# First-round transposed activations move from two buffers to five, with a finer first transpose and reordered setup work on PE, ACT and DVE

A Trainium2 kernel in raw Bass, reviewed for correctness before it was run.

## The reference

~~~python
import numpy as np
import jax
import jax.numpy as jnp
def _softmax(x, axis=-1):
    return jax.nn.softmax(x, axis=axis)
def _gelu(x):
    return jax.nn.gelu(x, approximate=True)
def _silu(x):
    return jax.nn.silu(x)
def _sigmoid(x):
    return jax.nn.sigmoid(x)
def _layernorm(x, axis=-1, eps=1e-05):
    m = jnp.mean(x, axis=axis, keepdims=True)
    v = jnp.var(x, axis=axis, keepdims=True)
    return (x - m) / jnp.sqrt(v + eps)
def _scatter_add(tgt, idx, src, axis=0):
    return tgt.at[idx].add(src)
def _segment_sum(src, seg, n):
    return jax.ops.segment_sum(src, seg, n)
kernel_name = 'mk_macaron_d1_jaxref_r4_055775'
def setup_inputs(seed: int=0):
    np.random.seed(seed)
    _w = jnp.asarray
    def _L0_attn_setup():
        import jax, jax.numpy as jnp
        import numpy as np
        D_MODEL = 256
        D_STATE = 16
        D_CONV = 4
        EXPAND = 2
        D_INNER = D_MODEL * EXPAND
        B_SZ = 2
        SEQ = 1024
        key = jax.random.key(seed)
        ks = jax.random.split(key, 11)
        rn = lambda i, shape, scale=1.0: jax.random.normal(ks[i], shape, jnp.float32) * scale
        return {'x': rn(0, (B_SZ, SEQ, D_MODEL)), 'W_in': rn(1, (D_MODEL, D_INNER), D_MODEL ** (-0.5)), 'b_in': rn(2, (D_INNER,), 0.01), 'conv_w': rn(3, (D_INNER, 1, D_CONV), 0.1), 'conv_b': rn(4, (D_INNER,), 0.01), 'A': rn(5, (D_STATE, D_STATE), 0.1), 'Bp': rn(6, (D_STATE,)), 'Cp': rn(7, (D_STATE,)), 'Dp': rn(8, (1,)), 'W_out': rn(9, (D_INNER, D_MODEL), D_INNER ** (-0.5)), 'b_out': rn(10, (D_MODEL,), 0.01)}
    _L0_attn_in = _L0_attn_setup()
    def _L0_ffn_setup():
        import jax, jax.numpy as jnp
        import numpy as np
        B, S, H, F, E = (1, 512, 256, 512, 8)
        def _swiglu(x, wg, wu, wd):
            return jax.nn.silu(x @ wg.T) * (x @ wu.T) @ wd.T
        key = jax.random.key(seed)
        ks = jax.random.split(key, 8)
        sc = 1.0 / np.sqrt(H)
        scf = 1.0 / np.sqrt(F)
        return {'hidden_states': jax.random.normal(ks[0], (B, S, H), jnp.float32), 'gate_w': jax.random.normal(ks[1], (E, H), jnp.float32) * sc, 'shared_gate': jax.random.normal(ks[2], (F, H), jnp.float32) * sc, 'shared_up': jax.random.normal(ks[3], (F, H), jnp.float32) * sc, 'shared_down': jax.random.normal(ks[4], (H, F), jnp.float32) * scf, 'r_gate': jax.random.normal(ks[5], (E, F, H), jnp.float32) * sc, 'r_up': jax.random.normal(ks[6], (E, F, H), jnp.float32) * sc, 'r_down': jax.random.normal(ks[7], (E, H, F), jnp.float32) * scf}
    _L0_ffn_in = _L0_ffn_setup()
    _d = {'L0_attn_x': _L0_attn_in['x'], 'L0_attn_W_in': _L0_attn_in['W_in'], 'L0_attn_b_in': _L0_attn_in['b_in'], 'L0_attn_conv_w': _L0_attn_in['conv_w'], 'L0_attn_conv_b': _L0_attn_in['conv_b'], 'L0_attn_A': _L0_attn_in['A'], 'L0_attn_Bp': _L0_attn_in['Bp'], 'L0_attn_Cp': _L0_attn_in['Cp'], 'L0_attn_Dp': _L0_attn_in['Dp'], 'L0_attn_W_out': _L0_attn_in['W_out'], 'L0_attn_b_out': _L0_attn_in['b_out'], 'L0_ffn_gate_w': _L0_ffn_in['gate_w'], 'L0_ffn_shared_gate': _L0_ffn_in['shared_gate'], 'L0_ffn_shared_up': _L0_ffn_in['shared_up'], 'L0_ffn_shared_down': _L0_ffn_in['shared_down'], 'L0_ffn_r_gate': _L0_ffn_in['r_gate'], 'L0_ffn_r_up': _L0_ffn_in['r_up'], 'L0_ffn_r_down': _L0_ffn_in['r_down']}
    _x0 = _d['L0_attn_x']
    _d['L0_attn_x'] = jax.random.normal(jax.random.fold_in(jax.random.key(seed), 1), (2, 2048, 256), dtype=_x0.dtype)
    del _x0
    return _d
def reference(L0_attn_x, L0_attn_W_in, L0_attn_b_in, L0_attn_conv_w, L0_attn_conv_b, L0_attn_A, L0_attn_Bp, L0_attn_Cp, L0_attn_Dp, L0_attn_W_out, L0_attn_b_out, L0_ffn_gate_w, L0_ffn_shared_gate, L0_ffn_shared_up, L0_ffn_shared_down, L0_ffn_r_gate, L0_ffn_r_up, L0_ffn_r_down):
    def _L0_attn_ref(x, W_in, b_in, conv_w, conv_b, A, Bp, Cp, Dp, W_out, b_out):
        import jax, jax.numpy as jnp
        import numpy as np
        D_MODEL = 256
        D_STATE = 16
        D_CONV = 4
        EXPAND = 2
        D_INNER = D_MODEL * EXPAND
        B_SZ = 2
        SEQ = 1024
        Bsz, S, _ = x.shape
        d_inner = W_in.shape[1]
        u = x @ W_in + b_in
        u = u.transpose(0, 2, 1)
        u = jax.lax.conv_general_dilated(u, conv_w, window_strides=(1,), padding=[(D_CONV - 1, 0)], dimension_numbers=('NCH', 'OIH', 'NCH'), feature_group_count=d_inner) + conv_b[None, :, None]
        u = u.transpose(0, 2, 1)
        At = jnp.tanh(A)
        def step(h, u_t):
            h = jnp.einsum('ij,bdj->bdi', At, h) + u_t[..., None] * Bp
            y = jnp.einsum('j,bdj->bd', Cp, h) + Dp[0] * u_t
            return (h, y)
        h0 = jnp.zeros((Bsz, d_inner, Bp.shape[0]), x.dtype)
        _, ys = jax.lax.scan(step, h0, u.transpose(1, 0, 2))
        y = jax.nn.silu(ys.transpose(1, 0, 2))
        return y @ W_out + b_out
    def _L0_ffn_ref(hidden_states, gate_w, shared_gate, shared_up, shared_down, r_gate, r_up, r_down):
        import jax, jax.numpy as jnp
        import numpy as np
        B, S, H, F, E = (1, 512, 256, 512, 8)
        def _swiglu(x, wg, wu, wd):
            return jax.nn.silu(x @ wg.T) * (x @ wu.T) @ wd.T
        b, s, h = hidden_states.shape
        x = hidden_states.reshape(-1, h)
        shared_out = _swiglu(x, shared_gate, shared_up, shared_down)
        logits = x @ gate_w.T
        top_id = jnp.argmax(logits, axis=-1)
        score = jax.nn.sigmoid(jnp.max(logits, axis=-1))
        xs = x * score[:, None]
        def body(acc, ws):
            wg, wu, wd, e = ws
            xe = jnp.where((top_id == e)[:, None], xs, 0.0)
            return (acc + _swiglu(xe, wg, wu, wd), None)
        acc0 = jnp.zeros_like(x)
        routed_out, _ = jax.lax.scan(body, acc0, (r_gate, r_up, r_down, jnp.arange(E)))
        return (shared_out + routed_out).reshape(b, s, h)
    x = L0_attn_x
    x = x + 0.5 * _L0_ffn_ref(_layernorm(x, axis=-1), L0_ffn_gate_w, L0_ffn_shared_gate, L0_ffn_shared_up, L0_ffn_shared_down, L0_ffn_r_gate, L0_ffn_r_up, L0_ffn_r_down)
    x = x + _L0_attn_ref(_layernorm(x, axis=-1), L0_attn_W_in, L0_attn_b_in, L0_attn_conv_w, L0_attn_conv_b, L0_attn_A, L0_attn_Bp, L0_attn_Cp, L0_attn_Dp, L0_attn_W_out, L0_attn_b_out)
    x = x + 0.5 * _L0_ffn_ref(_layernorm(x, axis=-1), L0_ffn_gate_w, L0_ffn_shared_gate, L0_ffn_shared_up, L0_ffn_shared_down, L0_ffn_r_gate, L0_ffn_r_up, L0_ffn_r_down)
    return x
_drawn_inputs = setup_inputs
def setup_inputs(seed=0):
    import zlib
    import numpy as np
    out = dict(_drawn_inputs(seed))
    spreads = {}
    factors = {'L0_attn_b_in': 5.005, 'L0_attn_b_out': 4.562}
    for name, (base, spread) in spreads.items():
        noise = np.random.default_rng([zlib.crc32(name.encode()), seed]).standard_normal(out[name].shape)
        drawn = base * np.exp(spread * noise) if base else spread * noise
        out[name] = jnp.asarray(drawn.astype(out[name].dtype))
    for name, factor in factors.items():
        out[name] = (out[name] * factor).astype(out[name].dtype)
    return out
~~~

## The kernel before

This version passed the check below.

Parts that the change does not touch are left out, as marked.

~~~python
from contextlib import ExitStack
import concourse.bass as bass
from concourse import mybir
F32 = mybir.dt.float32
F32R = mybir.dt.float32r
BF16 = mybir.dt.bfloat16
I32 = mybir.dt.int32
ALU = mybir.AluOpType
ACT = mybir.ActivationFunctionType
AX = mybir.AxisListType
P = 128
LN_EPS = 1e-5
def build(nc, x, w_routed, w_shared, gate_w, w_in, w_out, vecs, b_in, b_out, ssm_a, ssm_bc, ssm_d, out):
    T, H = x.shape
    E, _, W = w_routed.shape
    C = w_in.shape[2]
    N = ssm_a.shape[0]
    KB = H // P
    FB = W // (2 * KB * P + H)
    F = FB * P
    CB = C // P
    GT = 4
    GN = GT * P
    NT = T // P
    NG = NT // GT
    NB = 2
    GB = NG // NB
    NH = NG // 2
    NS = NT + E - 1
    RING = 3
    ROW_RING = 5
    assert NS % RING == 0 and W == 2 * KB * F + FB * H and GT == CB == FB
    UP0, DN0 = KB * F, 2 * KB * F
    ZERO_STORES = -(-NS // (2 * GT))
    CH = 2 * P
    NC = GB * GN // CH
    FH = KB * P
    RG = 32
    xt = x.rearrange("(t p) h -> p t h", p=P)
    ot = out.rearrange("(t p) h -> p t h", p=P)
    xs_dram = nc.dram_tensor("xs_sorted", (NS * P, H), F32, kind="Internal").ap()
    ys_dram = nc.dram_tensor("ys_sorted", (NS * P, H), F32, kind="Internal").ap()
    xt_dram = nc.dram_tensor("xT_kept", (NG * P, KB * GN), F32, kind="Internal").ap()
# ... lines 44 to 46 left out
    k_dram = nc.dram_tensor("k_padded", (1, P + CH), F32, kind="Internal")
    s_dram = nc.dram_tensor("step_response", (NC, CH), F32, kind="Internal")
    with ExitStack() as ctx:
        def sb(name, shape, dt, stack=ctx):
            return stack.enter_context(nc.sbuf_tensor(name, shape, dt))
        def sem(name):
            return ctx.enter_context(nc.semaphore(name))
# ... lines 54 to 79 left out
        HH = sb("HH", [P, NB, FH], F32R)
# ... lines 81 to 114 left out
        PQ = sb("PQ", [N, 2, 2, N], F32)
        At = sb("At", [N, N], F32)
        VO = sb("VO", [N, 2, CH], F32)
        SS = sb("SS", [N, CH], F32)
        GS = sb("GS", [N, 1 + NC], F32)
        CP = sb("CP", [N, NC], F32)
        RS = sb("RS", [N, P], F32)
        QR = sb("QR", [N, P], F32)
        OQ = sb("OQ", [N, CH], F32)
        VR = sb("VR", [P, 2, P], F32)
        QF = sb("QF", [P, P], F32)
        ST = sb("ST", [NC, CH], F32)
        kpad = sb("kpad", [1, P + CH], F32)
        HV = sb("HV", [P, CH], F32)
        bo_f = sb("bo_f", [1, H], F32)
        bo_t = sb("bo_t", [1, H], F32)
        mv2 = sb("mv2", [P, NG, GT, 2], F32)
        sb("base_pad", [P, 88], F32)
        routed = ExitStack()
        wr_raw = sb("wr_raw", [P, W], F32, routed)
        wr_hi = sb("wr_hi", [P, 2, W], F32R, routed)
        wr_lo = sb("wr_lo", [P, 2, W], F32R, routed)
        routed.close()
        final = ExitStack()
        yr = sb("yr", [P, 6 * GT, H], F32, final)
        final.close()
        spare = ExitStack()
        sb("spare_pad", [P, 4 * W], F32, spare)
        more_rows = sb("more_rows", [P, 3 * GT, H], F32, spare)
        spare.close()
        early = ExitStack()
        sb("early_pad", [P, 3 * W], F32, early)
        zeros = sb("zeros", [P, 2 * GT, H], F32, early)
        xTf_odd = sb("xTf_odd", [P, KB, GN], F32, early)
        ws_raw = sb("ws_raw", [P, W], F32, early)
        early.close()
        raw = ExitStack()
        wio_raw = sb("wio_raw", [P, 2, KB * C], F32, raw)
        bi_f = sb("bi_f", [1, C], F32, raw)
        raw.close()
        over = ExitStack()
        v = sb("v", [P, 2, CB, GN], F32, over)
        win_hi = sb("win_hi", [P, KB, C], F32R, over)
        win_lo = sb("win_lo", [P, KB, C], F32R, over)
        wout_hi = sb("wout_hi", [P, CB, H], F32R, over)
        wout_lo = sb("wout_lo", [P, CB, H], F32R, over)
        xh = sb("xh", [P, GT, H], F32R, over)
# ... lines 162 to 165 left out
        def bank(name):
            return ctx.enter_context(nc.psum_tensor(name, [P, 512], F32))
        B = [bank(f"bank{i}") for i in range(8)]
        XT = B[0:2]
        LG = B[0]
        G2, U2, D2 = B[2:4], B[4:6], B[6:8]
        UB, ZB, OB, SB_ = B[2:4], B[4:6], B[6:8], B[1]
        PF = (B[0], G2[0])
        R1_LG = (D2[0],) * (FB + 1) + (G2[1], U2[1], G2[1])
        LAST_LG = D2[0]
# ... lines 176 to 255 left out
        s_xsl = [sem(f"xs_slot_loaded{j}") for j in range(RING)]
        s_mt = sem("m_xT_done")
        s_mxh = sem("m_xT_hi_done")
        s_mxl = sem("m_xT_lo_done")
        s_mg = sem("m_gate_done")
        s_mu = sem("m_up_done")
        s_msg = sem("m_silu_done")
        s_mh = sem("m_h_done")
        s_mth = sem("m_hT_done")
        s_mhh = sem("m_hT_hi_done")
        s_mhl = sem("m_hT_lo_done")
        s_ye = sem("m_y_copied")
        s_yst = [sem(f"y_stored{j}") for j in range(RING)]
        s_ga = [sem(f"gathered{g}") for g in range(NG)]
        s_fad = sem("gathered_rows_added")
        s_out = sem("out_stored")
        s_wio = sem("w_io_loaded")
        s_wioh = sem("w_io_hi_done")
        s_wiol = sem("w_io_lo_done")
        s_ainit = sem("attn_zeroed")
        s_csum = sem("w_in_columns_summed")
        s_wfix = sem("w_in_with_bias")
        s_step = sem("step_response_loaded")
        s_xa = sem("ln2_applied")
        s_xnh = sem("ln2_hi_done")
        s_xnl = sem("ln2_lo_done")
        s_zp = sem("mixed_done")
        s_zh = sem("mixed_hi_done")
        s_zl = sem("mixed_lo_done")
        s_stp = sem("state_done")
        s_hhh = sem("state_hi_done")
# ... lines 287 to 317 left out
        ORDER = ((0, 7, 1, 2, 4, 5, 6, 3), (6, 7, 0, 1, 2, 3, 4, 5))
        def group_of(n): return n % NB * GB + n // NB
        def n_of(g): return g % GB * NB + g // GB
        def half_groups(L, half): return ORDER[L][1:NH + 1] if half == 0 else ORDER[L][NH + 1:]
        def c_s(L, g): return L * NG + ORDER[L].index(g)
        def load_of(L, g): return ORDER[L].index(g) - 2
        def place_s(L, g): return load_of(L, g) % 2
        def loaded_s(L, g): return 16 * (3 * L + load_of(L, g) // 2 + 1)
        def t_r1(g): return g
        def t_ln3(n): return NG + n
        def t_s(L, g): return t_ln3(n_of(g)) if L else t_r1(g)
        def kept_part(place, kb):
            return xg[:, place, :, :].rearrange("p t h -> p (t h)")[:, kb * GN:(kb + 1) * GN]
        KEPT = (ORDER[0][2:], tuple(n_of(g) for g in ORDER[1][2:]))
        def stored(L, i): return 16 * (L * len([j for j in KEPT[0] if j % 2 == i % 2])
                                       + len([j for j in KEPT[L] if j % 2 == i % 2 and j <= i]))
        def xTf_r1(g): return (xTf, xTf_odd)[g % 2]
        def row_buffer(k):
            b = k % ROW_RING
            return rows[:, b * GT:(b + 1) * GT, :] if b < 2 else more_rows[:, (b - 2) * GT:(b - 1) * GT, :]
        def row_uses(L, k): return L * len(range(k % ROW_RING, NG, ROW_RING)) + k // ROW_RING
        ON_ACT = (1, 3, 4, 5)
        ON_DVE = (0, 2, 6, 7)
        def xn_ready(g):
            return (s_xna, ON_ACT.index(g) + 1) if g in ON_ACT else (s_xn, ON_DVE.index(g) + 1)
        def f_r1(g): return g
        def f_ln3(n): return NG + n
        def k_r1(g): return g
        LATE = half_groups(1, 1)
        PLAIN = (LATE[0], 0, LATE[1], 2, 1, LATE[2])
        GATHERED = (LATE[0], 0, 6, LATE[1], 2, 7, 1, LATE[2])
        ADDED = [{}, {1: PLAIN[0:1], 3: PLAIN[1:2]}, {0: PLAIN[2:3], 2: PLAIN[3:4], FB: PLAIN[4:5]}]
# ... lines 350 to 357 left out
        def _(pe):
            def setup_ssm(step):
                if step == 0:
                    pe.wait_ge(s_seta, 1)
# ... lines 362 to 395 left out
            def setup_toeplitz():
                pe.wait_ge(s_hank, 16)
                pe.wait_ge(s_flv, 2)
                pe.matmul(B[1][:, 0:CH], anti[:, :], HV[:, :], start=True, stop=True,
                          skip_group_check=True).then_inc(s_tzp, 1)
            def transposes(place, ready_sem, ready, cuts, copies, banks=XT):
                pe.wait_ge(ready_sem, ready)
                if not isinstance(cuts, int) or cuts > 0:
# ... lines 404 to 406 left out
                for kb in range(KB):
                    for t in range(GT):
                        mm = pe.transpose(banks[kb][:, t * P:(t + 1) * P],
                                          xg[:, place, t, kb * P:(kb + 1) * P], ident[:, :])
                    mm.then_inc(s_xt, 1)
            def logits(f, bank=LG):
                pe.wait_ge(s_xf, 2 * f + 2)
                xTf = xTf_r1(f) if f < NG else xTf_r1(0)
                for kb in range(KB):
                    for r in range(P // RG):
                        rs = slice(r * RG, (r + 1) * RG)
                        tokens = xTf[:, kb, :].rearrange("p (t q) -> p t q", t=GT)[:, :, rs]
                        mm = pe.matmul(bank[rs, 0:P], gw_f[:, kb, :], tokens, start=(kb == 0), stop=(kb == KB - 1),
                                       skip_group_check=True, tile_position=(0, r * RG))
                mm.then_inc(s_lg, 1)
            def prefix(L, o):
                pe.wait_ge(s_oh, L + 1)
# ... lines 424 to 427 left out
            def shared_gu(L, g, fb, between=None):
# ... lines 429 to 434 left out
                for o, c0, done in ((G2[fb % 2], 0, s_g), (U2[fb % 2], UP0, s_u)):
                    if done is s_u and between is not None:
                        between()
                    for kb in range(KB):
                        cs = slice(c0 + kb * F + fb * P, c0 + kb * F + (fb + 1) * P)
                        mm = mm3(pe, o[:, :], ws_hi[:, cs], ws_lo[:, cs], xT_hi[:, kb, :],
                                 xT_lo[:, kb, :], start=(kb == 0), stop=(kb == KB - 1))
                    mm.then_inc(done, 1)
            def shared_down(L, g, fb, tokens=range(GT)):
                n = c_s(L, g)
                pe.wait_ge(s_hl, 4 * n + fb + 1)
                for t in tokens:
# ... lines 447 to 451 left out
                    if fb == FB - 1 and t % 2 == 1:
                        mm.then_inc(s_d, 1)
            def shared(L, half):
                groups = half_groups(L, half)
# ... lines 456 to 500 left out
            MXT, MG, MU, MHT, MY = B[0], B[2], B[3], B[4], B[6]
            def m_transpose(L, s, j, use):
                pe.wait_ge(s_xsl[j], 16 * (L * (NS // RING) + use + 1))
                for kb in range(KB):
                    mm = pe.transpose(MXT[:, kb * P:(kb + 1) * P], rows[:, j, kb * P:(kb + 1) * P],
                                      ident[:, :])
                mm.then_inc(s_mt, 1)
            def m_gate_up(L, s, e, par):
                q = L * NS + s
                pe.wait_ge(s_wl, e + (L * E + 1))
                pe.wait_ge(s_mxl, q + 1)
                for o, c0, done in ((MG, 0, s_mg), (MU, UP0, s_mu)):
                    for kb in range(KB):
# ... lines 514 to 516 left out
                        mm = mm3(pe, o[:, :], xT_hi[:, kb, 0:P], xT_lo[:, kb, 0:P], wh, wl,
                                 start=(kb == 0), stop=(kb == KB - 1))
                    mm.then_inc(done, 1)
            def m_down(L, s, par):
                q = L * NS + s
                pe.wait_ge(s_mhl, q + 1)
                for fb in range(FB):
# ... lines 524 to 526 left out
                    mm = mm3(pe, MY[:, 0:H], hT_hi[:, fb, 0:P], hT_lo[:, fb, 0:P], wh, wl,
                             start=(fb == 0), stop=(fb == FB - 1))
                mm.then_inc(s_slot, 1)
            def m_transpose_h(L, s):
                pe.wait_ge(s_mh, L * NS + s + 1)
                for fb in range(FB):
                    mm = pe.transpose(MHT[:, fb * P:(fb + 1) * P], hf[:, 0, fb * P:(fb + 1) * P],
                                      ident[:, :])
                mm.then_inc(s_mth, 1)
            def expert_of(s):
                e = pe.value_load(slot_e[0:1, bass.ds(s, 1)], min_val=0, max_val=E - 1)
# ... lines 538 to 578 left out
            def mix_chunk(n, c, seen):
# ... lines 580 to 594 left out
                for kb in range(KB):
                    mm = pe.matmul(ZB[kb][:, c * CH:(c + 1) * CH], HH[:, b, kb * P:(kb + 1) * P], oo[:, :],
                                   start=False, stop=True, skip_group_check=True)
                    if c == 1:
                        mm.then_inc(s_zp, 1)
                if c == 0 and n > 0:
                    pe.wait_ge(s_hhl, 2 * n)
# ... lines 602 to 611 left out
            def w_in_part(n, cb):
# ... lines 613 to 617 left out
                for kb in range(KB):
                    mm = mm3(pe, UB[cb % 2][:, :], win_hi[:, kb, cs], win_lo[:, kb, cs], xT_hi[:, kb, :],
                             xT_lo[:, kb, :], start=(kb == 0), stop=(kb == KB - 1))
                mm.then_inc(s_um, 1)
            def b_out_part(n):
                if n == 0:
# ... lines 624 to 629 left out
            def w_out_part(n, cb):
                pe.wait_ge(s_yl, 4 * n + cb + 1)
                for t in range(GT):
# ... lines 633 to 635 left out
                    if cb == CB - 1 and t % 2 == 1:
                        mm.then_inc(s_o, 1)
                if cb < CB - 1:
                    mm.then_inc(s_oc, 1)
            def ln3_transposes(n, states, cuts=0):
                pe.wait_ge(s_hhl, states)
# ... lines 642 to 681 left out
                shared_gu(1, g, 0)
                ln3_transposes(NG - 2, 2 * NG, c_s(1, g) + 1)
                pe.wait_ge(s_lgc, f_ln3(NG - 2))
                shared_gu(1, g, 1)
                pe.wait_ge(s_x2, 2 * NG)
                logits(f_ln3(NG - 2), D2[1])
                shared_gu(1, g, 2, lambda: ln3_transposes(NG - 1, 2 * NG, c_s(1, g) + 1))
                logits(f_ln3(NG - 1), LAST_LG)
                shared_gu(1, g, 3)
                pe.wait_ge(s_sg, 4 * c_s(1, g) + 3)
                prefix(1, PF[1])
                pe.wait_ge(s_lgc, 2 * NG)
                for fb in range(FB):
                    shared_down(1, g, fb)
            pe.sem_inc(s_slot, 1)
            def r1_transposes(g):
                ready_sem, ready = xn_ready(g)
                transposes(g % 2, ready_sem, ready, min(g, 1), f_r1(g))
            def r1_logits(g):
                if g == 0:
                    pe.wait_ge(s_late, 16 * 4)
                    pe.wait_ge(s_gwz, 1)
                if 1 <= g < FB + 1:
                    pe.wait_ge(s_lgc, g)
                elif g == FB + 1:
                    pe.wait_ge(s_sg, FB)
                elif g == FB + 2:
                    pe.wait_ge(s_h, FB)
                elif g == FB + 3:
                    pe.wait_ge(s_lgc, g - 1)
                logits(f_r1(g), R1_LG[g])
            setup_ssm(0)
            setup_ssm(1)
            pe.wait_ge(s_const, 2)
            r1_transposes(0)
            pe.wait_ge(s_wsl, 1)
            shared_gu(0, 0, 0)
            r1_logits(0)
            setup_ssm(2)
            r1_transposes(1)
            shared_gu(0, 0, 1)
            r1_logits(1)
            r1_transposes(2)
            setup_ssm(3)
            setup_ssm(4)
            r1_logits(2)
            setup_ssm(5)
            r1_transposes(3)
            pe.wait_ge(s_wsl, 2)
            shared_gu(0, 0, 2)
            r1_logits(3)
            setup_ssm(6)
            r1_transposes(4)
            shared_gu(0, 0, 3)
            r1_logits(4)
            r1_transposes(5)
            setup_ssm(7)
            setup_ssm(8)
            r1_logits(5)
            r1_transposes(6)
            setup_ssm(9)
            setup_ssm(10)
            r1_logits(6)
            r1_transposes(7)
            pe.wait_ge(s_wsl, 3)
            pe.wait_ge(s_setv, 12)
            pe.wait_ge(s_lgc, FB + 1)
            shared_down(0, 0, 0)
            r1_logits(7)
            shared_down(0, 0, 1)
            shared_down(0, 0, 2)
            shared_down(0, 0, 3)
            shared(0, 0)
            routed_slots(0)
            shared(0, 1)
            attention()
# ... lines 758 to 762 left out
        def _(act):
            def hi(o, i):
                return act.activation(o, i, ACT.Copy)
            def xt_hi(m):
                for kb in range(KB):
                    act.wait_ge(s_xt, 2 * m + kb + 1)
                    hi(xT_hi[:, kb, :], XT[kb][:, :]).then_inc(s_xh, 1)
            def xt_kept_hi(L, g):
                p = place_s(L, g)
# ... lines 772 to 776 left out
                for kb in range(KB):
                    hi(xT_hi[:, kb, :], kept_part(p, kb)).then_inc(s_xh, 1)
            def xt_copy(m, dst=xTf, banks=XT):
                for kb in range(KB):
                    act.wait_ge(s_xt, 2 * m + kb + 1)
                    act.activation(dst[:, kb, :], banks[kb][:, :], ACT.Copy).then_inc(s_xf, 1)
            def s_silu(L, g, fb):
# ... lines 784 to 825 left out
            MXT, MG, MHT, MY = B[0], B[2], B[4], B[6]
# ... lines 827 to 854 left out
            def ln2_apply(n):
# ... lines 856 to 859 left out
                for t in range(GT):
                    ins = act.activation(xg[:, 0, t, :], acc[:, g * GT + t, :], ACT.Identity,
                                         bias=shift[:, p, t:t + 1], scale=rstd[:, p, t:t + 1])
                ins.then_inc(s_xa, 1)
            def ln2_hi(n):
                act.wait_ge(s_xa, n + 1)
                if n > 0:
                    act.wait_ge(s_stp, 2 * n)
                hi(xh[:, :, :], xg[:, 0, :, :]).then_inc(s_xnh, 1)
            def state_hi(n, c):
                act.wait_ge(s_stp, 2 * n + c + 1)
# ... lines 871 to 877 left out
            def ln3_apply(n):
                p = g = group_of(n)
                act.wait_ge(s_nb3, n + 1)
                if n > 0:
                    act.wait_ge(s_xt, 2 * t_ln3(n))
                for t in range(GT):
                    ins = act.activation(xg[:, 1, t, :], acc[:, g * GT + t, :], ACT.Identity,
                                         bias=shift[:, p, t:t + 1], scale=rstd[:, p, t:t + 1])
                ins.then_inc(s_xn3, 1)
            def ln3_copy(n):
                if n - 1 in KEPT[1]:
                    act.wait_ge(s_xc[(n - 1) % 2], stored(1, n - 1))
                xt_copy(t_ln3(n))
            def first_tap(n, cb):
# ... lines 892 to 899 left out
                act.activation(v[:, n % 2, cb, :], UB[cb % 2][:, :], ACT.Copy,
                               scale=vec[:, cb, 3:4]).then_inc(s_tap3, 1)
            def y_silu(n, cb):
                act.wait_ge(s_vb, 4 * n + cb + 1)
                act.activation(v[:, n % 2, cb, :], v[:, n % 2, cb, :], ACT.Silu).then_inc(s_y, 1)
# ... lines 905 to 914 left out
            def attention():
# ... lines 916 to 920 left out
                for n in range(NG):
# ... lines 922 to 926 left out
                    if live(n - 1):
                        y_round(n - 1, 2)
                    if live(n - 3):
                        ln3_copy(n - 3)
                    if live(n - 1):
                        y_silu(n - 1, 3)
                    if live(n + 1):
                        state_hi(n + 1, 0)
                    if n == 0:
                        first_tap(n, 2)
                    if live(n + 2):
                        ln2_apply(n + 2)
                    if live(n - 1):
                        y_round(n - 1, 3)
                    if live(n):
                        if n > 0:
                            first_tap(n, 2)
                        y_silu(n, 0)
                        y_round(n, 0)
                    if live(n + 1):
                        mix_hi(n + 1)
                    if live(n):
                        y_silu(n, 1)
                        first_tap(n, 3)
                        y_round(n, 1)
                    if live(n + 1):
                        state_hi(n + 1, 1)
                    if live(n - 2):
                        ln3_apply(n - 2)
                    if live(n + 2):
                        ln2_hi(n + 2)
            def attention_end():
                g, n = ORDER[1][0], NG - 1
                y_silu(n, 2)
                y_round(n, 2)
                ln3_copy(n - 2)
# ... lines 963 to 992 left out
            act.dma_start(dd[:, :], ssm_d).then_inc(s_late, 16)
            act.dma_start(vec[:, :, :], vecs).then_inc(s_late, 16)
            act.dma_start(bo_f[:, :], b_out).then_inc(s_late, 16)
            def ws_high(part, pair):
                act.wait_ge(s_wsraw[part], 16)
                hi(ws_part(ws_hi, part, pair), ws_part(ws_raw, part, pair)).then_inc(s_wsh, 1)
            def norm_apply(g):
                act.wait_ge(s_nb1, ON_ACT.index(g) + 1)
                if g >= 2:
                    act.wait_ge(s_xt, 2 * (t_r1(g - 2) + 1))
                for t in range(GT):
                    ins = act.activation(xg[:, g % 2, t, :], acc[:, g * GT + t, :], ACT.Identity,
                                         bias=shift[:, g, t:t + 1], scale=rstd[:, g, t:t + 1])
                ins.then_inc(s_xna, 1)
            def r1_copy(g):
                if g - 2 in KEPT[0]:
                    act.wait_ge(s_xc[g % 2], stored(0, g - 2))
                xt_copy(t_r1(g), xTf_r1(g))
            act.wait_ge(s_small, 16 * 2)
            act.activation(At[:, :], A2[:, 0:N], ACT.Tanh)
            act.activation(PQ[:, 0, :, :].rearrange("n a m -> n (a m)"), A2[:, :], ACT.Tanh).then_inc(s_seta, 1)
            ws_high(0, 0)
            xt_hi(0)
            norm_apply(1)
            ws_high(0, 1)
            act.wait_ge(s_xl, 2)
            r1_copy(0)
            s_silu(0, 0, 0)
            r1_copy(1)
            norm_apply(3)
            s_silu(0, 0, 1)
            r1_copy(2)
            norm_apply(4)
            r1_copy(3)
            norm_apply(5)
            s_silu(0, 0, 2)
            s_hi(0, 0, 0)
            ws_high(1, None)
            r1_copy(4)
            s_hi(0, 0, 1)
            s_silu(0, 0, 3)
            r1_copy(5)
            s_hi(0, 0, 2)
# ... lines 1036 to 1049 left out
        def _(dve):
            def lo(o, full, h):
                return dve.tensor_tensor(o, full, f32(h), ALU.subtract)
            def xt_lo(c):
                for kb in range(KB):
                    dve.wait_ge(s_xh, 2 * c + kb + 1)
                    lo(xT_lo[:, kb, :], XT[kb][:, :], xT_hi[:, kb, :]).then_inc(s_xl, 1)
            def xt_kept_lo(L, g):
                for kb in range(KB):
                    dve.wait_ge(s_xh, 2 * c_s(L, g) + kb + 1)
                    lo(xT_lo[:, kb, :], kept_part(place_s(L, g), kb), xT_hi[:, kb, :]).then_inc(s_xl, 1)
            def norm_stats(k, g, place, means_place, st=s_st, means=s_mv, to=mv):
                for t in range(GT):
                    ins = dve.bn_stats(stats[:, place, t, :], acc[:, g * GT + t, :])
                ins.then_inc(st, 1)
                wait_apart(dve, st, k + 1)
                for t in range(GT):
                    ins = dve.bn_aggr(to[:, means_place, t, :], stats[:, place, t, :])
                ins.then_inc(means, 1)
            def norm_apply(g):
                dve.wait_ge(s_rs, g + 1)
                if g >= 2:
                    dve.wait_ge(s_xt, 2 * (t_r1(g - 2) + 1))
                for t in range(GT):
                    ins = dve.tensor_scalar(xg[:, g % 2, t, :], acc[:, g * GT + t, :],
                                            mv[:, g, t, 0:1], rstd[:, g, t:t + 1],
                                            ALU.subtract, ALU.mult)
                ins.then_inc(s_xn, 1)
            def ln2_stats(n):
                k = LN2_ORDER.index(n)
                wait_apart(dve, s_ga[group_of(n)], 64)
                norm_stats(k, group_of(n), k % 2, n, s_st2, s_mv2, mv2)
            def ln3_stats(n):
                wait_apart(dve, s_x2, 2 * n + 2)
                norm_stats(n, group_of(n), 2 + n % 2, group_of(n), s_st3, s_mv3)
            def copy_logits(g, count, bank=LG):
                dve.wait_ge(s_lg, count)
                dve.transpose(tiles(lg, g).rearrange("p t e -> p (t e)"), bank[:, 0:P]).then_inc(s_lgc, 1)
            steps = [0]
            def chained(ins):
                steps[0] += 1
                ins.then_inc(s_rt, 1)
                dve.wait_ge(s_rt, steps[0])
            def choose(L):
# ... lines 1094 to 1117 left out
            def slot_experts(src):
# ... lines 1119 to 1128 left out
                dve.tensor_copy(slot_e[:, :], sef[:, :]).then_inc(s_tab, 1)
            def s_mult(L, g, fb):
                q = 4 * c_s(L, g) + fb
                dve.wait_ge(s_sg, q + 1)
# ... lines 1133 to 1277 left out
            def scale_rows(L, k):
# ... lines 1279 to 1283 left out
                for t in range(GT):
                    ins = dve.tensor_scalar(row_buffer(k)[:, t, :], acc[:, g * GT + t, :], mv[:, g, t, 0:1],
                                            rscale[:, g, t:t + 1], ALU.subtract, ALU.mult)
                ins.then_inc(s_scl, 1)
            def shared(L, half):
                groups = half_groups(L, half)
# ... lines 1290 to 1303 left out
            SCALED = ({}, {1: (4,), 3: (5,)}, {0: (6,), 2: (7,)}, {})
            MXT, MU, MHT = B[0], B[3], B[4]
# ... lines 1306 to 1329 left out
            def ln2_lo(n):
                dve.wait_ge(s_xnh, n + 1)
                lo(xl[:, :, :], xg[:, 0, :, :], xh[:, :, :]).then_inc(s_xnl, 1)
            def state_lo(n, c):
                dve.wait_ge(s_hhh, 2 * n + c + 1)
# ... lines 1335 to 1340 left out
            def taps(n, cb):
# ... lines 1342 to 1344 left out
                for k in (2, 1, 0):
# ... lines 1346 to 1348 left out
                    dve.scalar_tensor_tensor(vb_[:, d:GN], UB[cb % 2][:, 0:GN - d], vec[:, cb, k:k + 1], vb_[:, d:GN],
                                             ALU.mult, ALU.add).then_inc(s_tap if k else s_v, 1)
            def add_out(n, a):
                dve.wait_ge(s_o, 2 * n + a + 1)
# ... lines 1353 to 1427 left out
            def setup_start():
# ... lines 1429 to 1435 left out
                for r in range(4):
                    ins = dve.tensor_copy(RS[:, r * RG:r * RG + N], ident[0:N, 0:N])
                ins.then_inc(s_setv, 1)
            def setup_ssm(step):
                o = B[7]
                dve.wait_ge(s_setp, step + 1)
# ... lines 1442 to 1453 left out
                dve.tensor_copy(PQ[:, (step + 1) % 2, :, :],
                                o[0:N, CH:CH + 2 * N].rearrange("n (a m) -> n a m", a=2)).then_inc(s_setv, 1)
            def r1_stats(g):
                dve.wait_ge(s_x[g], 16)
                norm_stats(g, g, g % 4, g)
            def ws_low(part, pair):
                dve.wait_ge(s_wsh, pair + 1 if part == 0 else 3)
                dve.tensor_tensor(ws_part(ws_lo, part, pair), ws_part(ws_raw, part, pair),
                                  f32(ws_part(ws_hi, part, pair)), ALU.subtract).then_inc(s_wsl, 1)
            def r1_copy_logits(g):
                copy_logits(g, g + 1, R1_LG[g])
            r1_stats(0)
            setup_start()
            setup_ssm(0)
            norm_apply(0)
            r1_stats(1)
            ws_low(0, 0)
            xt_lo(0)
            r1_stats(2)
            r1_stats(3)
            setup_ssm(1)
            ws_low(0, 1)
            norm_apply(2)
            setup_ssm(2)
            r1_copy_logits(0)
            r1_stats(4)
            r1_stats(5)
            setup_ssm(3)
            r1_copy_logits(1)
            setup_ssm(4)
            r1_copy_logits(2)
            s_mult(0, 0, 0)
            setup_ssm(5)
            r1_stats(6)
            r1_stats(7)
            s_mult(0, 0, 1)
            s_lo(0, 0, 0)
            setup_ssm(6)
            r1_copy_logits(3)
            norm_apply(6)
            s_lo(0, 0, 1)
            dve.wait_ge(s_hl, 1)
            s_mult(0, 0, 2)
            dve.wait_ge(s_hl, 2)
            s_mult(0, 0, 3)
            setup_ssm(7)
            r1_copy_logits(4)
            setup_ssm(8)
            norm_apply(7)
            setup_ssm(9)
            r1_copy_logits(5)
            ws_low(1, None)
            setup_ssm(10)
            s_lo(0, 0, 2)
            r1_copy_logits(6)
            s_lo(0, 0, 3)
            r1_copy_logits(7)
            choose(0)
            xt_lo(c_s(0, NG - 1))
            row_scales(0)
            scale_rows(0, 0)
            add_shared(0, 0)
            shared(0, 0)
            routed_slots(0)
            shared(0, 1)
            attention()
# ... lines 1520 to 1524 left out
        def _(pool):
            done = [0]
            def row_step(ins):
                done[0] += 1
                ins.then_inc(s_row, 1)
                pool.wait_ge(s_row, done[0])
            def rsqrt(k, q, place, means=s_mv, added=s_ve, made=s_rs, var=None, counted=None):
                wait_apart(pool, means, (k if counted is None else counted) + 1)
                var = mv[:, place, :, 1:2].squeeze(2) if var is None else var
                pool.tensor_scalar(ve[:, q, :], var, LN_EPS, None, ALU.add).then_inc(added, 1)
# ... lines 1535 to 1574 left out
            edges = [0]
            def edge_step(ins):
                edges[0] += 1
                ins.then_inc(s_edge, 1)
            def edge_bias(n):
                h = halo[:, (n - 2) % 4, :, :]
# ... lines 1581 to 1618 left out
                while d >= 1:
                    row_step(pool.tensor_tensor(t3[:, :, 0:d], t3[:, :, 0:d], t3[:, :, d:2 * d], ALU.add))
                    d //= 2
                row_step(pool.tensor_copy(pos[:, :], t3[:, :, 0:1].squeeze(2)))
            def scatter(L):
                for k, g in enumerate(ORDER[L]):
                    pool.wait_ge(s_scl, L * NG + k + 1)
                    for t in range(GT):
                        tt = g * GT + t
                        pool.indirect_dma_start(
                            out=xs_dram, out_offset=bass.IndirectOffsetOnAxis(ap=pos[:, tt:tt + 1], axis=0),
                            in_=row_buffer(k)[:, t, :], in_offset=None).then_inc(s_sct[k % ROW_RING], 16)
                    if 1 <= k <= CUTS:
                        cut_part(L, k - 1)
                    if k == 3:
                        load_hi(L, 1)
                    if k == CUTS:
                        load_raw(L, 1)
            def load_raw(L, e):
                k = L * E + e
                if k > 0:
                    pool.wait_ge(s_wl, k)
                pool.dma_start(wr_raw[:, :], w_routed[e, :, :]).then_inc(s_wraw, 16)
            def load_hi(L, e):
                pool.dma_start(wr_hi[:, e % 2, :], w_routed[e, :, :]).then_inc(s_wh, 16)
            def load_expert(L, e, free=None):
                load_raw(L, e)
                if free is not None:
                    wait_apart(pool, s_slot, free)
                load_hi(L, e)
            CUTS = 6
            def cut_part(L, i):
# ... lines 1651 to 1657 left out
                if i == CUTS - 1:
                    ins.then_inc(s_wl, 1)
            def cut_expert(L, e):
                k = L * E + e
# ... lines 1662 to 1691 left out
            LAST_ROWS = {1: (0, 1), 2: (2,), 3: (3,)}
            def rows_stored(L):
                most = 16 * (NS // RING)
                for j in range(RING):
                    need = pool.value_load(y_need[0:1, j:j + 1], min_val=16 * (NT // RING), max_val=most)
                    wait_apart(pool, s_yst[j], need + L * most)
            def pstep(ins, n):
                ins.then_inc(s_const, 1)
                pool.wait_ge(s_const, n)
            pool.memset(mhalf[:, :], -0.5)
            pool.memset(ident[:, :], 0.0).then_inc(s_zid, 1)
            pool.wait_ge(s_zid, 1)
            pstep(pool.affine_select(ident[:, :], ident[:, :], pattern=[[-1, P]], compare_op=ALU.not_equal,
# ... lines 1705 to 1745 left out
            pool.dma_start(step[:, :, :].rearrange("p i t -> p (i t)"),
                           bass.AP(s_dram, 0, [[0, P], [1, GB * GN]])).then_inc(s_step, 16)
            gather(2, s_ga[2])
            gather(NG - 1, s_ga[NG - 1])
# ... lines 1750 to 1801 left out
        def _(sp):
# ... lines 1803 to 1830 left out
            def keep(f, i, src, g):
                sp.wait_ge(s_xf, 2 * f + 2)
                sp.dma_start(xt_kept[:, g, :], src[:, :, :].rearrange("p k n -> p (k n)")).then_inc(s_xc[i % 2], 16)
            def kept_load(L, i):
                g = ORDER[L][i + 2]
                if i >= 2:
                    sp.wait_ge(s_xl, 2 * c_s(L, ORDER[L][i]) + 2)
                n = n_of(g) if L else g
                sp.wait_ge(s_xc[n % 2], stored(L, n))
                p = place_s(L, g)
                sp.dma_start(xg[:, p, :, :].rearrange("p t h -> p (t h)"), xt_kept[:, g, :]).then_inc(s_xg[p], 16)
            for g in sorted(KEPT[0]):
                keep(f_r1(g), g, xTf_r1(g), g)
            sp.wait_ge(s_xt, 2 * (t_r1(NG - 2) + 1))
            kept_load(0, 0)
            sp.wait_ge(s_xt, 2 * (t_r1(NG - 1) + 1))
            kept_load(0, 1)
            sp.wait_ge(s_rsv, 3)
# ... lines 1849 to 1863 left out
            keep(f_ln3(n), n, xTf, group_of(n))
            sp.wait_ge(s_xt, 2 * (t_ln3(NG - 1) + 1))
            for i in range(1, 5):
                kept_load(1, i)
# ... lines 1868 to 1883 left out
def kernel(L0_attn_x, L0_attn_W_in, L0_attn_b_in, L0_attn_conv_w, L0_attn_conv_b, L0_attn_A, L0_attn_Bp,
# ... lines 1885 to 1896 left out
    A = np.asarray(L0_attn_A)
# ... lines 1898 to 1915 left out
    aps = {k: nc.dram_tensor(k, a.shape, mybir.dt.from_np(a.dtype), kind="ExternalInput").ap()
           for k, a in arrays.items()}
    out = nc.dram_tensor("out", (nb * s, h), F32, kind="ExternalOutput").ap()
# ... lines 1919 to 1922 left out
~~~

## The change

The change shortens the start of the kernel by giving the first-round transposed activations five SBUF buffers in place of two. The three new buffers lie in the unused third of the early pad, so ACT copies no longer wait for the DRAM store of two groups earlier. The first group is normalized and transposed row tile by row tile, and the small state-space setup steps are spread more evenly between transposes, gate/up products and logits. The expert load that later covers the new buffers waits for all the stores, and one ACT step in attention runs earlier.

~~~diff
--- before.py
+++ after.py
@@ -142,9 +142,10 @@
         sb("spare_pad", [P, 4 * W], F32, spare)
         more_rows = sb("more_rows", [P, 3 * GT, H], F32, spare)
         spare.close()
         early = ExitStack()
-        sb("early_pad", [P, 3 * W], F32, early)
+        sb("early_pad", [P, 2 * W], F32, early)
+        xTf_more = [sb(f"xTf_{i}", [P, KB, GN], F32, early) for i in range(3)]
         zeros = sb("zeros", [P, 2 * GT, H], F32, early)
         xTf_odd = sb("xTf_odd", [P, KB, GN], F32, early)
         ws_raw = sb("ws_raw", [P, W], F32, early)
         early.close()
@@ -267,8 +268,9 @@
         s_ye = sem("m_y_copied")
         s_yst = [sem(f"y_stored{j}") for j in range(RING)]
         s_ga = [sem(f"gathered{g}") for g in range(NG)]
         s_fad = sem("gathered_rows_added")
+        s_tile = sem("first_rows_normalized")
         s_out = sem("out_stored")
         s_wio = sem("w_io_loaded")
         s_wioh = sem("w_io_hi_done")
         s_wiol = sem("w_io_lo_done")
@@ -330,9 +332,9 @@
             return xg[:, place, :, :].rearrange("p t h -> p (t h)")[:, kb * GN:(kb + 1) * GN]
         KEPT = (ORDER[0][2:], tuple(n_of(g) for g in ORDER[1][2:]))
         def stored(L, i): return 16 * (L * len([j for j in KEPT[0] if j % 2 == i % 2])
                                        + len([j for j in KEPT[L] if j % 2 == i % 2 and j <= i]))
-        def xTf_r1(g): return (xTf, xTf_odd)[g % 2]
+        def xTf_r1(g): return (xTf, xTf_odd, *xTf_more)[g % 5]
         def row_buffer(k):
             b = k % ROW_RING
             return rows[:, b * GT:(b + 1) * GT, :] if b < 2 else more_rows[:, (b - 2) * GT:(b - 1) * GT, :]
         def row_uses(L, k): return L * len(range(k % ROW_RING, NG, ROW_RING)) + k // ROW_RING
@@ -693,8 +695,18 @@
                 pe.wait_ge(s_lgc, 2 * NG)
                 for fb in range(FB):
                     shared_down(1, g, fb)
             pe.sem_inc(s_slot, 1)
+            def first_transposes():
+                for t in range(GT):
+                    if t < GT - 1:
+                        pe.wait_ge(s_tile, t + 1)
+                    else:
+                        pe.wait_ge(s_xn, 1)
+                    for kb in range(KB):
+                        mm = pe.transpose(XT[kb][:, t * P:(t + 1) * P], xg[:, 0, t, kb * P:(kb + 1) * P], ident[:, :])
+                        if t == GT - 1:
+                            mm.then_inc(s_xt, 1)
             def r1_transposes(g):
                 ready_sem, ready = xn_ready(g)
                 transposes(g % 2, ready_sem, ready, min(g, 1), f_r1(g))
             def r1_logits(g):
@@ -712,35 +724,35 @@
                 logits(f_r1(g), R1_LG[g])
             setup_ssm(0)
             setup_ssm(1)
             pe.wait_ge(s_const, 2)
-            r1_transposes(0)
+            first_transposes()
             pe.wait_ge(s_wsl, 1)
             shared_gu(0, 0, 0)
             r1_logits(0)
             setup_ssm(2)
             r1_transposes(1)
+            setup_ssm(3)
             shared_gu(0, 0, 1)
             r1_logits(1)
+            setup_ssm(4)
             r1_transposes(2)
-            setup_ssm(3)
-            setup_ssm(4)
+            setup_ssm(5)
             r1_logits(2)
-            setup_ssm(5)
             r1_transposes(3)
+            setup_ssm(6)
             pe.wait_ge(s_wsl, 2)
             shared_gu(0, 0, 2)
             r1_logits(3)
-            setup_ssm(6)
+            setup_ssm(7)
             r1_transposes(4)
             shared_gu(0, 0, 3)
             r1_logits(4)
+            setup_ssm(8)
             r1_transposes(5)
-            setup_ssm(7)
-            setup_ssm(8)
             r1_logits(5)
+            setup_ssm(9)
             r1_transposes(6)
-            setup_ssm(9)
             setup_ssm(10)
             r1_logits(6)
             r1_transposes(7)
             pe.wait_ge(s_wsl, 3)
@@ -938,11 +950,11 @@
                         ln2_apply(n + 2)
                     if live(n - 1):
                         y_round(n - 1, 3)
                     if live(n):
+                        y_silu(n, 0)
                         if n > 0:
                             first_tap(n, 2)
-                        y_silu(n, 0)
                         y_round(n, 0)
                     if live(n + 1):
                         mix_hi(n + 1)
                     if live(n):
@@ -1004,20 +1016,20 @@
                     ins = act.activation(xg[:, g % 2, t, :], acc[:, g * GT + t, :], ACT.Identity,
                                          bias=shift[:, g, t:t + 1], scale=rstd[:, g, t:t + 1])
                 ins.then_inc(s_xna, 1)
             def r1_copy(g):
-                if g - 2 in KEPT[0]:
-                    act.wait_ge(s_xc[g % 2], stored(0, g - 2))
+                if g - 5 in KEPT[0]:
+                    act.wait_ge(s_xc[(g - 5) % 2], stored(0, g - 5))
                 xt_copy(t_r1(g), xTf_r1(g))
             act.wait_ge(s_small, 16 * 2)
             act.activation(At[:, :], A2[:, 0:N], ACT.Tanh)
             act.activation(PQ[:, 0, :, :].rearrange("n a m -> n (a m)"), A2[:, :], ACT.Tanh).then_inc(s_seta, 1)
             ws_high(0, 0)
             xt_hi(0)
-            norm_apply(1)
-            ws_high(0, 1)
             act.wait_ge(s_xl, 2)
             r1_copy(0)
+            ws_high(0, 1)
+            norm_apply(1)
             s_silu(0, 0, 0)
             r1_copy(1)
             norm_apply(3)
             s_silu(0, 0, 1)
@@ -1073,8 +1085,10 @@
                 for t in range(GT):
                     ins = dve.tensor_scalar(xg[:, g % 2, t, :], acc[:, g * GT + t, :],
                                             mv[:, g, t, 0:1], rstd[:, g, t:t + 1],
                                             ALU.subtract, ALU.mult)
+                    if g == 0 and t < GT - 1:
+                        ins.then_inc(s_tile, 1)
                 ins.then_inc(s_xn, 1)
             def ln2_stats(n):
                 k = LN2_ORDER.index(n)
                 wait_apart(dve, s_ga[group_of(n)], 64)
@@ -1465,44 +1479,44 @@
             r1_stats(0)
             setup_start()
             setup_ssm(0)
             norm_apply(0)
-            r1_stats(1)
             ws_low(0, 0)
             xt_lo(0)
+            r1_stats(1)
             r1_stats(2)
             r1_stats(3)
             setup_ssm(1)
             ws_low(0, 1)
             norm_apply(2)
             setup_ssm(2)
             r1_copy_logits(0)
             r1_stats(4)
+            setup_ssm(3)
             r1_stats(5)
-            setup_ssm(3)
             r1_copy_logits(1)
             setup_ssm(4)
-            r1_copy_logits(2)
             s_mult(0, 0, 0)
             setup_ssm(5)
+            r1_copy_logits(2)
             r1_stats(6)
+            setup_ssm(6)
             r1_stats(7)
             s_mult(0, 0, 1)
             s_lo(0, 0, 0)
-            setup_ssm(6)
             r1_copy_logits(3)
             norm_apply(6)
+            setup_ssm(7)
             s_lo(0, 0, 1)
             dve.wait_ge(s_hl, 1)
             s_mult(0, 0, 2)
             dve.wait_ge(s_hl, 2)
-            s_mult(0, 0, 3)
-            setup_ssm(7)
             r1_copy_logits(4)
             setup_ssm(8)
+            s_mult(0, 0, 3)
             norm_apply(7)
+            r1_copy_logits(5)
             setup_ssm(9)
-            r1_copy_logits(5)
             ws_low(1, None)
             setup_ssm(10)
             s_lo(0, 0, 2)
             r1_copy_logits(6)
@@ -1630,8 +1644,11 @@
                             in_=row_buffer(k)[:, t, :], in_offset=None).then_inc(s_sct[k % ROW_RING], 16)
                     if 1 <= k <= CUTS:
                         cut_part(L, k - 1)
                     if k == 3:
+                        if L == 0:
+                            for i in range(2):
+                                pool.wait_ge(s_xc[i], 16 * len([j for j in KEPT[0] if j % 2 == i]))
                         load_hi(L, 1)
                     if k == CUTS:
                         load_raw(L, 1)
             def load_raw(L, e):
~~~

## The check

The check is the build for the chip, then a run in the instruction-level simulator with its race detector on. The run must end, and the outputs must be finite and agree with the reference within bounds. The ways it can end:

A. it passes
B. a data race: two accesses to the same memory (SBUF, PSUM or DRAM) that nothing orders, a PSUM bank conflict among them
C. a semaphore race: a wait that different increments can meet, or an increment or clear that is not ordered with a wait and can change what the wait sees
D. deadlock or hang: instructions wait on each other for ever, whether the build finds the cycle, the simulator stops, or the run times out
E. NaN or inf turns up in an output or on the way
F. wrong values: finite, but they differ from the reference by more than the check allows
G. a read of memory that was never written or still holds another tile's data, or an access out of bounds
H. the build refuses the kernel: no space, an operand or instruction that the hardware rules do not allow, or a check of the builder such as low-precision accumulation
I. the chip stops the program with an error

## The review, before the run

**Layout.** W = 2·2·512 + 4·256 = 3072. Three `xTf_more` tiles of 1024 columns fill exactly one W, so `zeros`, `xTf_odd` and `ws_raw` keep their offsets. The new tiles sit at 2W..3W, which is `wr_hi[:, 1, :]`.
- Its first writer is `load_hi(0, 1)`. That now waits for 48 on both `s_xc`, which is all six keeps (1, 3, 5 and 2, 4, 6).
- PE's reads in `logits` end before `copy_logits`, `choose`, `scale_rows`, `s_scl` and the scatter. Safe.
- `xTf_odd` now also serves group 6 and lies under columns 2048..3071 of `wr_lo[:, 0]`. If `cut_part` cuts six equal pieces, pieces 4 and 5 run at k = 5 and 6, after that wait. Safe on that reading.

**First transposes.** `s_tile` gets three increments from DVE, and the fourth tile uses `s_xn`. `s_xt` still gains two, each on the last transpose of its bank. `norm_apply(2)` still waits for `s_xt` 2. Safe.

**Order of engines.** PE step k needs DVE step k-1, and DVE step k needs PE step k.
- PE ssm3 needs DVE ssm2, which sits before `r1_copy_logits(0)`.
- PE ssm7 needs DVE ssm6, which sits before `s_mult(0, 0, 1)`.
- DVE `norm_apply(6)` needs T4, which follows PE ssm7.
- DVE ssm8 follows L4, which needs only `copy_logits(3)` and `r1_copy(4)`.
- L6 needs `s_h` 4, and `s_mult(0, 0, 3)` comes before it.

No cycle found. The logits banks still wait on `s_lgc`, `s_sg` and `s_h` as before.

**Attention.** `y_silu(n, 0)` now precedes `first_tap(n, 2)`. The pair `y_silu(n, 1)`, `first_tap(n, 3)` already had that shape, so a cycle is unlikely, though some of those waits are not shown.

**Buffer reuse.** `r1_copy(5)` overwrites group 0's buffer. Group 0 is not kept, and `s_xt` 12 follows `logits(0)` in PE order. Group 6 reuses group 1's buffer and group 7 reuses group 2's, each guarded by `act.wait_ge(s_xc[(g - 5) % 2], stored(0, g - 5))`. Both thresholds are 16.

**Least trusted: `s_xc`.** There are five buffers but still two semaphores, chosen by `s_xc[i % 2]`. Keeps 1, 3 and 5 all add 16 to `s_xc[1]`; keeps 2, 4 and 6 all add 16 to `s_xc[0]`.

In the old version `r1_copy(3)` waited for `s_xc[1]` ≥ 16 before filling the buffer. `keep(3)` waits for `s_xf` ≥ 8, so it could not start until `keep(1)` had landed. Each semaphore had one DMA in flight, and a count of 16 named `keep(1)`.

Now `r1_copy(3)`, `r1_copy(4)` and `r1_copy(5)` wait on no keep. SP issues `keep(1)`, `keep(3)` and `keep(5)` with only `sp.wait_ge(s_xf, 2 * f + 2)` between them. All three can be in flight on `s_xc[1]` when ACT reaches `r1_copy(6)` and waits for 16.

A mix of several DMAs' engine completions can meet that wait while `keep(1)` still reads `xTf_odd`. `r1_copy(7)` has the same trouble with keeps 2, 4 and 6. So do the partial thresholds in `kept_load`: 16 for groups 1 and 2, 32 for groups 4 and 3. The waits for 48 are unambiguous.

Issue from one queue does not help. The Trainium skill's "DMA: Bandwidth & Descriptors" says completion is not FIFO per issuing engine, and that each in-flight slot needs its own semaphore. The kernel follows that elsewhere with `s_x[g]`, `s_xsl[j]`, `s_yst[j]` and `s_ga[g]`.

Simulated values may still come out right. The race detector should object to the wait itself before any data conflict on the buffer.

**Numerics.** The arithmetic is unchanged.

A 0.19, B 0.08, C 0.64, D 0.05, E 0.005, F 0.01, G 0.01, H 0.01, I 0.005

Forecast: C

## The result

The version failed with a semaphore race.

~~~text
SemaphoreRace: Activation (I-6306) waits for semaphore $156 xT_kept_odd >= 16, which can be met by SP (I-10230) (incremented it to 16) and also by SP (I-10234) (incremented it to 32): on hardware the wait may pass after either.
~~~

## The repair

A later version passed the same check. Against the failing version:

~~~diff
--- before.py
+++ after.py
@@ -137,20 +137,19 @@
         routed.close()
         final = ExitStack()
         yr = sb("yr", [P, 6 * GT, H], F32, final)
         final.close()
         spare = ExitStack()
         sb("spare_pad", [P, 4 * W], F32, spare)
         more_rows = sb("more_rows", [P, 3 * GT, H], F32, spare)
         spare.close()
         early = ExitStack()
-        sb("early_pad", [P, 2 * W], F32, early)
-        xTf_more = [sb(f"xTf_{i}", [P, KB, GN], F32, early) for i in range(3)]
+        sb("early_pad", [P, 3 * W], F32, early)
         zeros = sb("zeros", [P, 2 * GT, H], F32, early)
         xTf_odd = sb("xTf_odd", [P, KB, GN], F32, early)
         ws_raw = sb("ws_raw", [P, W], F32, early)
         early.close()
         raw = ExitStack()
         wio_raw = sb("wio_raw", [P, 2, KB * C], F32, raw)
         bi_f = sb("bi_f", [1, C], F32, raw)
         raw.close()
         over = ExitStack()
@@ -327,19 +326,19 @@
         def loaded_s(L, g): return 16 * (3 * L + load_of(L, g) // 2 + 1)
         def t_r1(g): return g
         def t_ln3(n): return NG + n
         def t_s(L, g): return t_ln3(n_of(g)) if L else t_r1(g)
         def kept_part(place, kb):
             return xg[:, place, :, :].rearrange("p t h -> p (t h)")[:, kb * GN:(kb + 1) * GN]
         KEPT = (ORDER[0][2:], tuple(n_of(g) for g in ORDER[1][2:]))
         def stored(L, i): return 16 * (L * len([j for j in KEPT[0] if j % 2 == i % 2])
                                        + len([j for j in KEPT[L] if j % 2 == i % 2 and j <= i]))
-        def xTf_r1(g): return (xTf, xTf_odd, *xTf_more)[g % 5]
+        def xTf_r1(g): return (xTf, xTf_odd)[g % 2]
         def row_buffer(k):
             b = k % ROW_RING
             return rows[:, b * GT:(b + 1) * GT, :] if b < 2 else more_rows[:, (b - 2) * GT:(b - 1) * GT, :]
         def row_uses(L, k): return L * len(range(k % ROW_RING, NG, ROW_RING)) + k // ROW_RING
         ON_ACT = (1, 3, 4, 5)
         ON_DVE = (0, 2, 6, 7)
         def xn_ready(g):
             return (s_xna, ON_ACT.index(g) + 1) if g in ON_ACT else (s_xn, ON_DVE.index(g) + 1)
         def f_r1(g): return g
@@ -1011,20 +1010,20 @@
             def norm_apply(g):
                 act.wait_ge(s_nb1, ON_ACT.index(g) + 1)
                 if g >= 2:
                     act.wait_ge(s_xt, 2 * (t_r1(g - 2) + 1))
                 for t in range(GT):
                     ins = act.activation(xg[:, g % 2, t, :], acc[:, g * GT + t, :], ACT.Identity,
                                          bias=shift[:, g, t:t + 1], scale=rstd[:, g, t:t + 1])
                 ins.then_inc(s_xna, 1)
             def r1_copy(g):
-                if g - 5 in KEPT[0]:
-                    act.wait_ge(s_xc[(g - 5) % 2], stored(0, g - 5))
+                if g - 2 in KEPT[0]:
+                    act.wait_ge(s_xc[g % 2], stored(0, g - 2))
                 xt_copy(t_r1(g), xTf_r1(g))
             act.wait_ge(s_small, 16 * 2)
             act.activation(At[:, :], A2[:, 0:N], ACT.Tanh)
             act.activation(PQ[:, 0, :, :].rearrange("n a m -> n (a m)"), A2[:, :], ACT.Tanh).then_inc(s_seta, 1)
             ws_high(0, 0)
             xt_hi(0)
             act.wait_ge(s_xl, 2)
             r1_copy(0)
             ws_high(0, 1)
@@ -1639,21 +1638,18 @@
                     pool.wait_ge(s_scl, L * NG + k + 1)
                     for t in range(GT):
                         tt = g * GT + t
                         pool.indirect_dma_start(
                             out=xs_dram, out_offset=bass.IndirectOffsetOnAxis(ap=pos[:, tt:tt + 1], axis=0),
                             in_=row_buffer(k)[:, t, :], in_offset=None).then_inc(s_sct[k % ROW_RING], 16)
                     if 1 <= k <= CUTS:
                         cut_part(L, k - 1)
                     if k == 3:
-                        if L == 0:
-                            for i in range(2):
-                                pool.wait_ge(s_xc[i], 16 * len([j for j in KEPT[0] if j % 2 == i]))
                         load_hi(L, 1)
                     if k == CUTS:
                         load_raw(L, 1)
             def load_raw(L, e):
                 k = L * E + e
                 if k > 0:
                     pool.wait_ge(s_wl, k)
                 pool.dma_start(wr_raw[:, :], w_routed[e, :, :]).then_inc(s_wraw, 16)
             def load_hi(L, e):
~~~

## Which parts matter

Each of these was run through the same check:

- only the part of the repair at lines 336 to 336 (from `def xTf_r1(g): return (xTf, xTf_odd, *xTf_more)[g % 5]`) of the failing version: failed with a data race ("RaceCondition: Single-core race (core 0) / WRITE(xTf_odd) without proper synchronization with prior op READ(xTf_odd) that updates xT_kept_odd to 16, but this WRITE only waited on xT_kept_odd >= 0. The prior op is SDMA packets on HWDGE queue of SP (qSPDynamicHW) engines 0,1,2,3,4,5,6,7,8,9,10,11,12,13,14,15 (#10 on engine 0). / Prior Instruction I-10230 :  SP DMACopy wait:S[xTf_done]>=4 out=[dt.float32@xT_kept_set+131072:[[1024, 128], [1, 1024]]] in=[dt.float32@xTf_odd_set:[[1024, 128], [1, 1024]]] queue=qSPDynamicHW mode=Copy oob_is_err=True cce_op=AluOp")
- only the part of the repair at lines 1020 to 1021 (from `if g - 5 in KEPT[0]:`) of the failing version: passed the check
- only the part of the repair at lines 1648 to 1650 (from `if L == 0:`) of the failing version: failed with a semaphore race, as before

## Why

The fault is the new wait in `r1_copy`: `if g - 5 in KEPT[0]:` with `act.wait_ge(s_xc[(g - 5) % 2], stored(0, g - 5))`. The buffers went from two to five, but the stores still count on two semaphores, through `.then_inc(s_xc[i % 2], 16)` in `keep`.

`KEPT[0]` holds groups 1, 2, 4, 5, 6 and 3. The odd ones, 1, 3 and 5, all add 16 to `s_xc[1]`. SP issues them in sorted order, and each waits only for `sp.wait_ge(s_xf, 2 * f + 2)`.

In the version before, the old wait did two jobs. It guarded the reused buffer, and it kept one store in flight per semaphore:
- `r1_copy(3)` waited for `s_xc[1]` ≥ `stored(0, 1)` = 16.
- `keep(3)` needs `s_xf` ≥ 8, which only `r1_copy(3)` brings about.
- So `keep(3)` could not start until `keep(1)` had finished, and a count of 16 meant `keep(1)`.

With `g - 5`, copies 3, 4 and 5 wait for no store, since -2, -1 and 0 are not in `KEPT[0]`. `keep(1)`, `keep(3)` and `keep(5)` may then overlap. The first odd wait on ACT is in `r1_copy(6)`, with a threshold of 16.

Among the printed ACT waits on `s_xc`, this is the only one on `s_xc[1]` at 16. `r1_copy(7)` uses `s_xc[0]`, and the `ln3_copy` waits lie above 48. The message fits: I-10230 counts to 16 and I-10234 counts to 32. If both builds number alike, I-10230 is `keep(1)`: the data-race message of the line-336 run shows it reading `xTf_odd` after `xTf_done` ≥ 4. I-10234 is then the next odd store, `keep(3)`.

The runs of parts decide what cures it. Restoring `g - 2` in `r1_copy` alone passed, with all five buffers and the Pool wait still in place. That cures the race rather than hiding it. `keep(3)` again depends on `keep(1)` through `r1_copy(3)`, and `keep(5)` on `keep(3)` through `r1_copy(5)`, whose threshold is 32. The even stores are chained the same way. The reused buffers stay covered, because `r1_copy(3)` and `r1_copy(4)` have waited for `keep(1)` and `keep(2)` before `r1_copy(6)` and `r1_copy(7)` overwrite them. The price is that ACT waits once more for the store of two groups earlier, which the five buffers were meant to avoid.

Going back to two buffers alone failed with a data race. Group 3 is then written into `xTf_odd` with no wait on that store (`>= 0`) while `keep(1)` may be reading it. Removing the Pool waits alone left the semaphore race as it was. So the pad layout, the buffer count and the Pool wait are not the fault. The full repair drops the extra buffers as well, but the check did not need that.

`first_transposes`, `s_tile`, the reordered setup steps and the `y_silu` move are untouched by the repair and present in both passing runs.

A repair that keeps the overlap would give each buffer its own semaphore, for example indexed by `i % 5`, with `stored` and every other user of `s_xc` adapted. Groups 1 and 6 would then share one, and `keep(6)` already depends on `r1_copy(6)`. Not run.

The evidence does not settle whether the later partial waits, in `r1_copy(7)` and in `kept_load`, would have been reported too. The tool printed one message. It also does not show whether any value came out wrong.

## On a chip

It could do harm: `r1_copy(6)` may overwrite `xTf_odd` while `keep(1)` still reads it, which would corrupt the kept copy of group 1. This rests on the code and on the Trainium skill page "DMA: Bandwidth & Descriptors", which says that two DMAs in flight on one semaphore can fill a count together before the earlier one has landed. No chip run is shown, and how often the stores would overlap that far is unknown.

## The review in hindsight

The review forecast C and named the wait that the tool reported. The deciding step was "Now `r1_copy(3)`, `r1_copy(4)` and `r1_copy(5)` wait on no keep." It came from comparing the new wait with what the old one had also ordered: `keep(3)` needs `s_xf` ≥ 8, so the old wait inside `r1_copy(3)` had kept `keep(1)` and `keep(3)` apart on their semaphore, and the later copies did the same for the other stores.

The first look, under "Buffer reuse", listed the same wait as a guard with "Both thresholds are 16". The review then asked whose increments make up that 16, which is the question that separates a buffer that is guarded from a count that is unambiguous.

Its further claims, that `r1_copy(7)` and the partial thresholds in `kept_load` suffer the same way, are plausible from the code, but no message confirms them. The threshold of 32 for group 3 is doubtful: in `ORDER[0]` group 5 comes before group 3, so if the loads not shown run in that order, SP has already waited for 48 on that semaphore. The other areas it called safe are present in the run that restored only the `r1_copy` wait, and that run passed.

## What to carry to other kernels

When a change deepens a buffer ring, deepen the completion semaphores with it, or keep the waits that leave one DMA in flight per semaphore. Ask of each wait which DMAs could be in flight on that semaphore when it is reached. A wait that is loosened or moved later may also have been what kept successive DMAs on one semaphore apart, so list everything it ordered, not only the buffer it guarded. A wait for the total of every increment that can have been issued by then is unambiguous; for a partial count, check that no DMA beyond the counted ones can start before all the counted ones have finished.
